# A change to a kernel

A Trainium2 kernel in raw Bass. Each change is traced through the code before it is run; then its result is given, and at the end why.

## The reference

~~~python
import numpy as np
import jax
import jax.numpy as jnp
def _softmax(x, axis=-1):
    return jax.nn.softmax(x, axis=axis)
def _gelu(x):
    return jax.nn.gelu(x, approximate=True)
def _silu(x):
    return jax.nn.silu(x)
def _sigmoid(x):
    return jax.nn.sigmoid(x)
def _layernorm(x, axis=-1, eps=1e-05):
    m = jnp.mean(x, axis=axis, keepdims=True)
    v = jnp.var(x, axis=axis, keepdims=True)
    return (x - m) / jnp.sqrt(v + eps)
def _scatter_add(tgt, idx, src, axis=0):
    return tgt.at[idx].add(src)
def _segment_sum(src, seg, n):
    return jax.ops.segment_sum(src, seg, n)
kernel_name = 'mk_gnn_ffn_d1_gnn_r32_56d0f5'
def setup_inputs(seed: int=0):
    np.random.seed(seed)
    _w = jnp.asarray
    def _rec_inputs():
        import jax
        import jax.numpy as jnp
        _gk = jax.random.key(seed)
        x = -0.0002117 + 1 * jax.random.normal(jax.random.fold_in(_gk, 1), (3125, 256), jnp.float32)
        _s = jax.random.randint(jax.random.fold_in(_gk, 2), (25000,), 0, 3125, jnp.int32)
        _d = jax.random.randint(jax.random.fold_in(_gk, 3), (25000,), 0, 3125, jnp.int32)
        _loop = jnp.arange(3125, dtype=jnp.int32)
        src = jnp.concatenate([_s, _d, _loop])
        dst = jnp.concatenate([_d, _s, _loop])
        _o = jnp.argsort(dst, stable=True)
        src = src[_o]
        dst = dst[_o]
        return (x, src, dst)
    x, src, dst = _rec_inputs()
    def _L0_gnn_setup():
        import jax, jax.numpy as jnp
        import numpy as np
        N_NODES = 3125
        N_EDGES = 50000
        NFEAT, NHID, NCLASS = (256, 512, 256)
        def _init_params(key):
            ks = jax.random.split(key, 8)
            s = 0.02
            p = {'W1a': jax.random.normal(ks[0], (NFEAT, NHID), jnp.float32) * s, 'b1a': jnp.zeros((NHID,), jnp.float32), 'W1b': jax.random.normal(ks[1], (NHID, NHID), jnp.float32) * s, 'b1b': jnp.zeros((NHID,), jnp.float32), 'W2a': jax.random.normal(ks[2], (NHID, NHID), jnp.float32) * s, 'b2a': jnp.zeros((NHID,), jnp.float32), 'W2b': jax.random.normal(ks[3], (NHID, NCLASS), jnp.float32) * s, 'b2b': jnp.zeros((NCLASS,), jnp.float32), 'eps1': jnp.zeros((), jnp.float32), 'eps2': jnp.zeros((), jnp.float32)}
            return p
        def _gin_agg(h, src, dst, eps, n_nodes):
            agg = jax.ops.segment_sum(h[src], dst, num_segments=n_nodes)
            return (1.0 + eps) * h + agg
        key = jax.random.key(seed)
        kx, ke, kp = jax.random.split(key, 3)
        x = jax.random.normal(kx, (N_NODES, NFEAT), jnp.float32)
        edge_index = jax.random.randint(ke, (2, N_EDGES), 0, N_NODES, jnp.int64)
        inp = {'x': x, 'edge_index': edge_index}
        inp.update(_init_params(kp))
        return inp
    _L0_gnn_all = _L0_gnn_setup()
    _L0_gnn_in = {k: v for k, v in _L0_gnn_all.items() if k in ('W1a', 'b1a', 'W1b', 'b1b', 'W2a', 'b2a', 'W2b', 'b2b', 'eps1', 'eps2')}
    del _L0_gnn_all
    def _L0_ffn_setup():
        import jax, jax.numpy as jnp
        import numpy as np
        B, S, D, E, H, K = (4, 128, 256, 8, 512, 2)
        key = jax.random.key(seed)
        ks = jax.random.split(key, 6)
        x = jax.random.normal(ks[0], (B, S, D), jnp.float32)
        Wg = jax.random.normal(ks[1], (D, E), jnp.float32) * 0.02
        bg = jnp.zeros((E,), jnp.float32)
        W1 = jax.random.normal(ks[2], (E, D, H), jnp.float32) * 0.02
        b1 = jnp.zeros((E, H), jnp.float32)
        W2 = jax.random.normal(ks[3], (E, H, D), jnp.float32) * 0.02
        b2 = jnp.zeros((E, D), jnp.float32)
        return {'x': x, 'Wg': Wg, 'bg': bg, 'W1': W1, 'b1': b1, 'W2': W2, 'b2': b2}
    _L0_ffn_all = _L0_ffn_setup()
    _L0_ffn_in = {k: v for k, v in _L0_ffn_all.items() if k in ('Wg', 'bg', 'W1', 'b1', 'W2', 'b2')}
    del _L0_ffn_all
    return {'x': x, 'src': src, 'dst': dst, 'L0_gnn_W1a': _L0_gnn_in['W1a'], 'L0_gnn_b1a': _L0_gnn_in['b1a'], 'L0_gnn_W1b': _L0_gnn_in['W1b'], 'L0_gnn_b1b': _L0_gnn_in['b1b'], 'L0_gnn_W2a': _L0_gnn_in['W2a'], 'L0_gnn_b2a': _L0_gnn_in['b2a'], 'L0_gnn_W2b': _L0_gnn_in['W2b'], 'L0_gnn_b2b': _L0_gnn_in['b2b'], 'L0_gnn_eps1': _L0_gnn_in['eps1'], 'L0_gnn_eps2': _L0_gnn_in['eps2'], 'L0_ffn_Wg': _L0_ffn_in['Wg'], 'L0_ffn_bg': _L0_ffn_in['bg'], 'L0_ffn_W1': _L0_ffn_in['W1'], 'L0_ffn_b1': _L0_ffn_in['b1'], 'L0_ffn_W2': _L0_ffn_in['W2'], 'L0_ffn_b2': _L0_ffn_in['b2']}
def reference(x, src, dst, L0_gnn_W1a, L0_gnn_b1a, L0_gnn_W1b, L0_gnn_b1b, L0_gnn_W2a, L0_gnn_b2a, L0_gnn_W2b, L0_gnn_b2b, L0_gnn_eps1, L0_gnn_eps2, L0_ffn_Wg, L0_ffn_bg, L0_ffn_W1, L0_ffn_b1, L0_ffn_W2, L0_ffn_b2):
    import jax
    import jax.numpy as jnp
    def _L0_gnn_ref(x, edge_index, W1a, b1a, W1b, b1b, W2a, b2a, W2b, b2b, eps1, eps2):
        import jax, jax.numpy as jnp
        import numpy as np
        N_NODES = 3125
        N_EDGES = 50000
        NFEAT, NHID, NCLASS = (256, 512, 256)
        def _init_params(key):
            ks = jax.random.split(key, 8)
            s = 0.02
            p = {'W1a': jax.random.normal(ks[0], (NFEAT, NHID), jnp.float32) * s, 'b1a': jnp.zeros((NHID,), jnp.float32), 'W1b': jax.random.normal(ks[1], (NHID, NHID), jnp.float32) * s, 'b1b': jnp.zeros((NHID,), jnp.float32), 'W2a': jax.random.normal(ks[2], (NHID, NHID), jnp.float32) * s, 'b2a': jnp.zeros((NHID,), jnp.float32), 'W2b': jax.random.normal(ks[3], (NHID, NCLASS), jnp.float32) * s, 'b2b': jnp.zeros((NCLASS,), jnp.float32), 'eps1': jnp.zeros((), jnp.float32), 'eps2': jnp.zeros((), jnp.float32)}
            return p
        def _gin_agg(h, src, dst, eps, n_nodes):
            agg = jax.ops.segment_sum(h[src], dst, num_segments=n_nodes)
            return (1.0 + eps) * h + agg
        src, dst = (edge_index[0], edge_index[1])
        n = x.shape[0]
        h = _gin_agg(x, src, dst, eps1, n)
        h = jax.nn.relu(h @ W1a + b1a)
        h = jax.nn.relu(h @ W1b + b1b)
        h = _gin_agg(h, src, dst, eps2, n)
        h = jax.nn.relu(h @ W2a + b2a)
        out = h @ W2b + b2b
        return out
    def _L0_ffn_ref(x, Wg, bg, W1, b1, W2, b2):
        import jax, jax.numpy as jnp
        import numpy as np
        B, S, D, E, H, K = (4, 128, 256, 8, 512, 2)
        Bv, Sv, Dv = x.shape
        gate_scores = x @ Wg + bg
        _, idx = jax.lax.top_k(gate_scores, K)
        mask = jax.nn.one_hot(idx, E, dtype=x.dtype).sum(axis=-2)
        xf = x.reshape(-1, Dv)
        mf = mask.reshape(-1, E)
        h = jax.nn.gelu(jnp.einsum('td,edh->teh', xf, W1) + b1[None], approximate=False)
        y = jnp.einsum('teh,ehd->ted', h, W2) + b2[None]
        out = jnp.einsum('ted,te->td', y, mf)
        return out.reshape(Bv, Sv, Dv)
    edge_index = jnp.stack([src, dst])
    x = x + _L0_gnn_ref(_layernorm(x, axis=-1), edge_index, L0_gnn_W1a, L0_gnn_b1a, L0_gnn_W1b, L0_gnn_b1b, L0_gnn_W2a, L0_gnn_b2a, L0_gnn_W2b, L0_gnn_b2b, L0_gnn_eps1, L0_gnn_eps2)
    x = x + _L0_ffn_ref(_layernorm(x, axis=-1)[None], L0_ffn_Wg, L0_ffn_bg, L0_ffn_W1, L0_ffn_b1, L0_ffn_W2, L0_ffn_b2)[0]
    return x
_drawn_inputs = setup_inputs
def setup_inputs(seed=0):
    import zlib
    import numpy as np
    out = dict(_drawn_inputs(seed))
    spreads = {'L0_gnn_b1a': (0.0, 0.1),
     'L0_gnn_b1b': (0.0, 0.1),
     'L0_gnn_b2a': (0.0, 0.1),
     'L0_gnn_b2b': (0.0, 0.1),
     'L0_ffn_bg': (0.0, 0.1),
     'L0_ffn_b1': (0.0, 0.282),
     'L0_ffn_b2': (0.0, 0.1)}
    factors = {}
    for name, (base, spread) in spreads.items():
        noise = np.random.default_rng([zlib.crc32(name.encode()), seed]).standard_normal(out[name].shape)
        drawn = base * np.exp(spread * noise) if base else spread * noise
        out[name] = jnp.asarray(drawn.astype(out[name].dtype))
    for name, factor in factors.items():
        out[name] = (out[name] * factor).astype(out[name].dtype)
    return out
~~~

## The kernel

This version passes the check below. Parts that the changes do not touch are left out, as marked.

~~~python
from contextlib import ExitStack
import concourse.bass as bass
from concourse import mybir
F32 = mybir.dt.float32
I32 = mybir.dt.int32
ALU = mybir.AluOpType
ACT = mybir.ActivationFunctionType
AX_X = mybir.AxisListType.X
ds = bass.ds
P = 128
LN_EPS = 1e-5
U = 9
R = 2 * U
GT = 5
G = 3
STEPS = 9
SB = 3
UB = 3
def gnn_moe_kernel(nc, x, src, dst, W1a, b1a, W1b, b1b, W2a, b2a, W2b, b2b, eps1, eps2,
                   Wg, bg, W1, b1, W2, b2, out):
    N, D = x.shape
    H = W1a.shape[1]
    E = Wg.shape[1]
    EDGES = src.shape[0]
    TILES = -(-N // P)
    FULL = N // P
    TAIL = N - FULL * P
    NP = TILES * P
    CHUNKS = -(-EDGES // P)
    EFULL = EDGES // P
    ETAIL = EDGES - EFULL * P
    ITEMS = CHUNKS + TILES
    TURNS = ITEMS // R
    GROUPS = TILES // GT
    GN = GT * P
    KD, KH = D // P, H // P
    BLK = 4
    EP = next(p for p in range(P, 0, -1) if EDGES % p == 0)
    EC = EDGES // EP
    BLOCKS = (2 * NP + E * (P - 1)) // P
    RB = TILES + 1
    BTURNS = BLOCKS // UB
    RW = D + 2
    assert ITEMS == TURNS * R + U and TILES == GROUPS * GT and ITEMS + R <= BLK * P and U % G == 0
    assert H == 512 and D == 256 and E == 8 and ETAIL > 0 and TAIL > 0 and EFULL == CHUNKS - 1
    assert BLOCKS == BTURNS * UB and TURNS + 2 <= P and BLOCKS <= 64
    with ExitStack() as ctx:
        def sb(name, shape, dt=F32):
            return ctx.enter_context(nc.sbuf_tensor(name, shape, dt))
        s = {}
        def S(name):
            if name not in s:
                s[name] = ctx.enter_context(nc.semaphore(name))
            return s[name]
        xn_d = nc.dram_tensor("xn_d", [NP, D], F32).ap()
        g_d = nc.dram_tensor("g_d", [NP, H], F32).ap()
        edges_d = nc.dram_tensor("edges_d", [CHUNKS + 1, 2 * P], I32).ap()
        tables_d = nc.dram_tensor("tables_d", [(BLK + 2) * P], I32).ap()
        rows_d = nc.dram_tensor("rows_d", [(E * RB + 1) * P, RW], F32).ap()
        y_d = nc.dram_tensor("y_d", [2 * NP + BLOCKS * P, D], F32).ap()
        xs = sb("xs", [P, TILES, D])
# ... lines 62 to 75 left out
        rows = late[:, 0:TILES * RW].rearrange("p (t r) -> p t r", t=TILES)
        block_cmp = late[:, TILES * RW:TILES * RW + 2 * BLOCKS * E].rearrange("p (k b e) -> p k b e", k=2, b=BLOCKS)
        ys = late[:, :].rearrange("p (k t d) -> p k t d", k=2, t=TILES)
# ... lines 79 to 88 left out
        xbT = flat[:, o:o + KD * P].rearrange("p (k n) -> p k n", k=KD); o += KD * P
        w_now = [flat[:, o + u * KD * H:o + (u + 1) * KD * H] for u in range(UB - 1)]; o += (UB - 1) * KD * H
# ... lines 91 to 107 left out
        before = sb("before", [P, P])
# ... lines 109 to 112 left out
        row_of = sb("row_of", [P, 1])
# ... lines 114 to 131 left out
        gates, top, first, second, either, at, total = parts[0:7]
# ... lines 133 to 136 left out
        slot_i = work[:, o + 2 * TILES:o + 4 * TILES].bitcast(I32).rearrange("p (k t) -> p k t", k=2)
# ... lines 138 to 145 left out
        w_now = [w.rearrange("p (k n) -> p k n", k=KD) for w in w_now]
        hbT = [hT[:, :, :], aT[:, :, :], stage[:, :].rearrange("p (k n) -> p k n", k=KH)]
        per_expert = sb("per_expert", [P, 5, E])
        blocks_i = sb("blocks_i", [P, E], I32)
        pad_slot = sb("pad_slot", [P, E], I32)
        block_expert = sb("block_expert", [P, BLOCKS])
        block_pos = sb("block_pos", [P, 2, BLOCKS])
        block_pos_i = sb("block_pos_i", [P, BLOCKS], I32)
        block_expert_i = sb("block_expert_i", [P, BLOCKS], I32)
        dest = sb("dest", [P, 3, BLOCKS])
        dest_i = sb("dest_i", [P, UB], I32)
        bank = [ctx.enter_context(nc.psum_tensor(f"bank{i}", [P, 512], F32)) for i in range(8)]
        sum_bank = [bank[b] for b in (0, 1, 2)]
        assert len(sum_bank) == SB and R % SB == 0 and STEPS == U
        NWEIGHTS = 13
# ... lines 161 to 166 left out
        stats_made, var_made, root_made, xn_made, xn_put = (
            S("stats_made"), S("var_made"), S("root_made"), S("xn_made"), S("xn_put"))
# ... lines 169 to 180 left out
        down_free = [S(f"down_free{L}") for L in range(2)]
# ... lines 182 to 186 left out
        picked, placed, slots_made, pads_made, blocks_made, scattered = (
            S("picked"), S("placed"), S("slots_made"), S("pads_made"), S("blocks_made"), S("scattered"))
        expert1_in, expert2_in, bias2_in = S("expert1_in"), S("expert2_in"), S("bias2_in")
        block_in = [S(f"block_in{u}") for u in range(UB)]
        bx_turned, bx_out, w_copied, bh, bg_out, by, by_out, dest_made = (
            S("bx_turned"), S("bx_out"), S("w_copied"), S("bh"), S("bg_out"), S("by"), S("by_out"), S("dest_made"))
        block_put = [S(f"block_put{u}") for u in range(UB)]
        ys_in = [S(f"ys_in{g}") for g in range(GROUPS)]
        first_added, summed, out_put = S("first_added"), S("summed"), S("out_put")
        dve = S("dve")
        def tile(a, t, n=1):
            return a[:, ds(t, n), :].rearrange("p t d -> p (t d)")
        block = ctx.enter_context(nc.Block())
        @block.sync
        def _(sp):
            sp.dma_start(dst_i, dst.rearrange("(p c) -> p c", p=EP)).then_inc(dst_in, 16)
            sp.dma_start(xs[:, 0:FULL, :], x[0:FULL * P, :].rearrange("(t p) d -> p t d", p=P)).then_inc(x_in, 16)
            sp.wait_ge(pad_made, 3)
            sp.dma_start(xs[0:TAIL, FULL, :], x[FULL * P:N, :]).then_inc(x_in, 16)
# ... lines 206 to 243 left out
            def put_tile(t, j):
                sp.wait_ge(down_free[0], t + 2)
                sp.dma_start(gd[ds(t, 1), :, :].rearrange("t p d -> (t p) d"), hb[:, j, :]).then_inc(g_put[j], 16)
# ... lines 247 to 257 left out
            sp.wait_ge(down[1], TILES)
            sp.dma_start(w2a_b2[:, 0:E * D], b2.rearrange("e d -> (e d)").rearrange("(a n) -> a n", a=1)
                         .to_broadcast([P, E * D])).then_inc(bias2_in, 16)
            def load_block(b, u):
                pos = sp.value_load(block_pos_i[0:1, ds(b, 1)], min_val=0, max_val=E * RB)
                sp.dma_start(xb[:, u, :], rows_d.rearrange("(b p) r -> b p r", p=P)[ds(pos, 1), :, :]
                             .rearrange("b p r -> (b p) r")).then_inc(block_in[u], 16)
            sp.wait_ge(blocks_made, 1)
            sp.wait_ge(scattered, 16 * (2 * TILES + E))
            sp.wait_ge(fill_put, 16)
            for u in range(UB):
                load_block(u, u)
            with sp.Fori(1, BTURNS) as n:
                for u in range(UB):
                    sp.wait_ge(bx_turned, n * UB + (u + 1 - UB))
                    sp.wait_ge(dest_made, n * UB + (u + 1 - UB))
                    load_block(n * UB + u, u)
            for u in range(UB):
                sp.wait_ge(block_put[u], 16 * BTURNS)
            for g in range(GROUPS):
                for k in range(2):
                    r0 = k * NP + g * GN
                    sp.dma_start(ys[:, k, g * GT:g * GT + GT, :],
                                 y_d[r0:r0 + GN, :].rearrange("(t p) d -> p t d", p=P)).then_inc(ys_in[g], 16)
            for g in range(GROUPS):
                sp.wait_ge(summed, g + 1)
                t0, t1 = g * GT, min(g * GT + GT, FULL)
                sp.dma_start(out[t0 * P:t1 * P, :].rearrange("(t p) d -> p t d", p=P), xs[:, t0:t1, :]).then_inc(out_put, 16)
            sp.dma_start(out[FULL * P:N, :], xs[0:TAIL, FULL, :]).then_inc(out_put, 16)
            sp.wait_ge(out_put, 16 * (GROUPS + 1))
        @block.gpsimd
        def _(pool):
            pool.memset(pad_rows[:, 0:P], 0).then_inc(pad_made, 1)
# ... lines 291 to 339 left out
            for g in range(GROUPS):
                pool.wait_ge(slots_made, g + 1)
                for t in range(g * GT, g * GT + GT):
                    for k in range(2):
                        pool.indirect_dma_start(rows_d[:, :], bass.IndirectOffsetOnAxis(slot_i[:, k, t:t + 1], 0),
                                                rows[:, t, :], None).then_inc(scattered, 16)
            pool.wait_ge(pads_made, 1)
            for e in range(E):
                pool.indirect_dma_start(rows_d[:, :], bass.IndirectOffsetOnAxis(pad_slot[:, e:e + 1], 0),
                                        fill[:, :], None).then_inc(scattered, 16)
            with pool.Fori(0, BTURNS) as n:
                for u in range(UB):
                    pool.wait_ge(by_out, n * UB + (u + 1))
                    pool.nop(nofuse=True)
                    pool.indirect_dma_start(y_d[:, :], bass.IndirectOffsetOnAxis(dest_i[:, u:u + 1], 0),
                                            yb[:, u, :], None).then_inc(block_put[u], 16)
        @block.scalar
        def _(act):
# ... lines 358 to 416 left out
                    act.wait_ge(xn2_turned, g * GT + (j + 1))
                    act.copy(gT[:, :, j * P:j * P + P],
                             bank[3 + (g * GT + j) % 2][:, 0:KD * P].rearrange("p (k n) -> p k n", k=KD)).then_inc(xn2_out, 1)
            def take_x(i):
                act.wait_ge(bx_turned, i + 1)
                act.copy(xbT, bank[3][:, 0:KD * P].rearrange("p (k n) -> p k n", k=KD)).then_inc(bx_out, 1)
            def gelu(i, u, first):
                e = act.value_load(block_expert_i[0:1, ds(i, 1)], min_val=0, max_val=E - 1)
                act.wait_ge(bh, i + 1)
                if not first:
                    act.wait_ge(by, i - 2)
                act.nop(nofuse=True)
                for k in range(KH):
                    act.activation(hbT[u][:, k, :], bank[u][:, k * P:k * P + P], ACT.Gelu,
                                   bias=b1_c[:, ds(e, 1), k:k + 1].rearrange("p e k -> p (e k)")).then_inc(bg_out, 1)
            act.wait_ge(blocks_made, 1)
            take_x(0)
            take_x(1)
            gelu(0, 0, True)
            for v in range(UB):
                take_x(v + 2)
                gelu(v + 1, (v + 1) % UB, v + 1 < UB)
            with act.Fori(1, BTURNS - 1) as n:
                for v in range(UB):
                    take_x(n * UB + (v + 2))
                    gelu(n * UB + (v + 1), (v + 1) % UB, False)
            take_x(BLOCKS - 1)
            gelu(BLOCKS - 2, 1, False)
            gelu(BLOCKS - 1, 2, False)
        @block.tensor
        def _(pe):
            pe.wait_ge(consts, 14)
# ... lines 449 to 455 left out
            def sum_item(L, n, s_, first):
                W = (D, H)[L]
# ... lines 458 to 561 left out
            def gate_group(g):
                if g:
                    pe.wait_ge(gate_out, g)
                for j in range(GT):
                    pe.wait_ge(xn2_out, g * GT + (j + 1))
                    for k in range(KD):
                        mm = pe.matmul(bank[6][:, j * E:j * E + E], gT[:, k, j * P:j * P + P], wg[:, k, :],
                                       start=(k == 0), stop=(k == KD - 1))
                mm.then_inc(gate_sum, 1)
            def place_group(g):
                pe.wait_ge(picked, g + 1)
                chosen = either[:, g * GT:g * GT + GT, :].rearrange("p t e -> p (t e)")
                pe.matmul(bank[0][:, 0:GT * E], before[:, :], chosen, start=True, stop=True).then_inc(placed, 1)
                pe.matmul(bank[1][:, 0:GT * E], ones[:, :], chosen, start=True, stop=True).then_inc(placed, 1)
# ... lines 576 to 580 left out
                place_group(g)
                if g + 1 < GROUPS:
                    gate_group(g + 1)
            def turn_x(i, u, n):
                pe.wait_ge(block_in[u], n * 16 + 16)
                for k in range(KD):
                    mm = pe.transpose(bank[3][:, k * P:k * P + P], xb[:, u, k * P:k * P + P], ident[:, :])
                mm.then_inc(bx_turned, 1)
            def first_product(i, u, first):
                pe.wait_ge(bx_out, i + 1)
                pe.wait_ge(w_copied, i + 1)
                if not first:
                    pe.wait_ge(bg_out, (i - 2) * KH)
                for m in range(KH):
                    for k in range(KD):
                        mm = pe.matmul(bank[u][:, m * P:m * P + P], w_now[u][:, k, m * P:m * P + P], xbT[:, k, :],
                                       start=(k == 0), stop=(k == KD - 1))
                mm.then_inc(bh, 1)
            def second_product(i, u, first):
                e = pe.value_load(block_expert_i[0:1, ds(i, 1)], min_val=0, max_val=E - 1)
                if not first:
                    pe.wait_ge(by_out, i - 2)
                for k in range(KH):
                    pe.wait_ge(bg_out, i * KH + (k + 1))
                    mm = pe.matmul(bank[5 + u][:, 0:D], hbT[u][:, k, :], we2[:, ds(e, 1), k, :].rearrange("p e n -> p (e n)"),
                                   start=(k == 0), stop=(k == KH - 1))
                mm.then_inc(by, 1)
            def step(n, v, first):
                i = n * UB + v
                first_product(i + 1, (v + 1) % UB, first and v + 1 < UB)
                turn_x(i + 2, (v + 2) % UB, n + (v + 2) // UB)
                second_product(i, v, first)
            pe.wait_ge(blocks_made, 1)
            pe.wait_ge(expert2_in, 16 * E)
            turn_x(0, 0, 0)
            first_product(0, 0, True)
            turn_x(1, 1, 0)
            for v in range(UB):
                step(0, v, True)
            with pe.Fori(1, BTURNS - 1) as n:
                for v in range(UB):
                    step(n, v, False)
            step(BTURNS - 1, 0, False)
            first_product(BLOCKS - 1, 2, False)
            second_product(BLOCKS - 2, 1, False)
            second_product(BLOCKS - 1, 2, False)
        @block.vector
        def _(v):
            made = [0]
            def then(ins):
                made[0] += 1
                ins.then_inc(dve, 1)
                v.wait_ge(dve, made[0])
# ... lines 634 to 672 left out
            then(v.tensor_tensor(chunk_, chunk_, past_, ALU.add))
            v.tensor_scalar(item_chunk_i[:, :], chunk_, float(CHUNKS), None, ALU.min).then_inc(chunk_ids, 1)
            then(v.tensor_scalar(first_node, tile_, float(P), None, ALU.mult))
            def statistics(made_sem, sources, base):
                with v.Fori(0, GROUPS) as g:
                    for j in range(GT):
                        v.bn_stats(tile(stats, g * GT + j), tile(sources, g * GT + j)).then_inc(made_sem, 1)
                v.wait_ge(made_sem, base + TILES)
            def rstd_of(roots, made_sem):
                veps, root, rec, quo, rstd = (ln[:, k, :] for k in range(5))
                mean, half_gap = mv[:, :, 0], mv[:, :, 1]
                st = [stats[:, :, k] for k in range(6)]
                v.tensor_tensor(mean, st[1], st[4], ALU.add)
                v.tensor_tensor(half_gap, st[1], st[4], ALU.subtract)
                then(v.tensor_tensor(veps, st[2], st[5], ALU.add))
                v.tensor_scalar(mean, mean, 0.5, None, ALU.mult)
                then(v.tensor_scalar(half_gap, half_gap, 0.5, None, ALU.mult))
                v.tensor_scalar(veps, veps, 1.0 / D, LN_EPS, ALU.mult, ALU.add)
                then(v.tensor_tensor(half_gap, half_gap, half_gap, ALU.mult))
                v.tensor_tensor(veps, veps, half_gap, ALU.add).then_inc(made_sem, 1)
                v.wait_ge(roots, 1)
                then(v.reciprocal(rec, root))
                then(v.tensor_tensor(quo, veps, rec, ALU.mult))
                then(v.tensor_tensor(quo, quo, root, ALU.add))
                then(v.tensor_scalar(quo, quo, 0.5, None, ALU.mult))
                then(v.reciprocal(rstd, quo))
# ... lines 699 to 719 left out
            def sources(L, i, s_):
                v.tensor_copy(idx[:, s_:s_ + G], src_col[:, ds(i, G)]).then_inc(idx_ready[L], 1)
# ... lines 722 to 769 left out
                            ALU.add).then_inc(residual_ready, 1)
            v.wait_ge(g_scaled, TILES)
            add_items(1)
            v.wait_ge(down_free[1], TILES + 1)
            statistics(stats_made, xs, TILES)
            rstd_of(x2_root, x2_var)
            def norm_group(g):
                if g == 0:
                    v.wait_ge(staged[1], TILES)
                for t in range(g * GT, g * GT + GT):
                    ins = v.tensor_scalar(rows[:, t, 0:D], xs[:, t, :], mv[:, t, 0:1], ln[:, 4, t:t + 1],
                                          ALU.subtract, ALU.mult)
                ins.then_inc(xn2_made, 1)
            def pick_group(g):
# ... lines 784 to 798 left out
                    ins = v.tensor_tensor(pick[:, ts, :], expert_id[:, :, :], top[:, ts, k:k + 1].to_broadcast([P, GT, E]),
                                          ALU.is_equal)
                then(ins)
                v.tensor_tensor(either[:, ts, :], first[:, ts, :], second[:, ts, :], ALU.add).then_inc(picked, 1)
            def place_group(g):
                ts = slice(g * GT, g * GT + GT)
                v.wait_ge(placed, 2 * g + 2)
                then(v.tensor_copy(total[:, ts, :], bank[1][:, 0:GT * E].rearrange("p (t e) -> p t e", e=E)))
                for e in range(E):
                    ins = v.tensor_tensor_scan(upto[:, g * GT + 1:g * GT + GT + 1, e], total[:, ts, e], total[:, ts, e],
                                               upto[:, g * GT, e:e + 1], ALU.add, ALU.bypass)
                then(ins)
                then(v.tensor_tensor(at[:, ts, :], bank[0][:, 0:GT * E].rearrange("p (t e) -> p t e", e=E), upto[:, ts, :],
                                     ALU.add))
                for pick in (first, second):
                    ins = v.tensor_tensor(pick[:, ts, :], pick[:, ts, :], at[:, ts, :], ALU.mult)
                then(ins)
                for k, pick in enumerate((first, second)):
                    ins = v.tensor_reduce(slot[:, k, ts], pick[:, ts, :], AX_X, ALU.add)
                then(ins)
                v.tensor_copy(slot_i[:, :, ts], slot[:, :, ts]).then_inc(slots_made, 1)
            then(v.tensor_copy(upto[:, 0, :], region[:, :]))
            norm_group(0)
            for g in range(GROUPS):
                if g + 1 < GROUPS:
                    norm_group(g + 1)
                pick_group(g)
                place_group(g)
            v.tensor_scalar(pad_slot[:, :], upto[:, TILES, :], row_of[:, :], None, ALU.add).then_inc(pads_made, 1)
            n_e, blocks_e, end_e, row_e, gap_e = (per_expert[:, k, :] for k in range(5))
            then(v.tensor_tensor(n_e, upto[:, TILES, :], region[:, :], ALU.subtract))
            then(v.tensor_scalar(blocks_i[:, :], n_e, float(P - 1), None, ALU.add))
            then(v.tensor_scalar(blocks_i[:, :], blocks_i[:, :], 7, None, ALU.arith_shift_right))
            then(v.tensor_copy(blocks_e, blocks_i[:, :]))
            then(v.tensor_tensor_scan(end_e, blocks_e, blocks_e, 0.0, ALU.add, ALU.bypass))
            v.tensor_scalar(row_e, end_e, float(P), None, ALU.mult)
            then(v.tensor_scalar(gap_e, blocks_e, -1.0, float(RB), ALU.mult, ALU.add))
            then(v.memset(gap_e[:, E - 1:E], float(E * RB)))
            for e in range(E):
                v.tensor_scalar(block_cmp[:, 0, :, e], block_row[:, :], row_e[:, e:e + 1], None, ALU.is_ge)
# ... lines 839 to 841 left out
            v.tensor_reduce(block_expert[:, :], block_cmp[:, 0, :, 0:E - 1], AX_X, ALU.add)
            then(v.tensor_reduce(block_pos[:, 0, :], block_cmp[:, 1, :, :], AX_X, ALU.add))
            v.tensor_copy(block_expert_i[:, :], block_expert[:, :])
            then(v.scalar_tensor_tensor(out=block_pos[:, 1, :], in0=block_row[:, :], scalar=1.0 / P, in1=block_pos[:, 0, :],
                                        op0=ALU.mult, op1=ALU.add))
            v.tensor_scalar(block_pos_i[:, :], block_pos[:, 1, :], float(E * RB), None, ALU.min).then_inc(blocks_made, 1)
            v.wait_ge(blocks_made, 1)
            def prepare(i, u, n, first):
                v.wait_ge(block_in[u], n * 16 + 16)
                node, expert = xb[:, u, D:D + 1], xb[:, u, D + 1:D + 2]
                v.tensor_scalar(dest[:, 0, ds(i, 1)], expert, block_expert[:, ds(i, 1)], float(NP), ALU.not_equal, ALU.mult)
                v.scalar_tensor_tensor(out=dest[:, 1, ds(i, 1)], in0=expert, scalar=0.0, in1=block_row[:, ds(i, 1)],
                                       op0=ALU.is_lt, op1=ALU.mult)
                v.tensor_copy(dest[:, 2, ds(i, 1)], node).then_inc(dest_made, 1)
                e = v.value_load(block_expert_i[0:1, ds(i, 1)], min_val=0, max_val=E - 1)
                if not first:
                    v.wait_ge(bh, i - 2)
                v.tensor_copy(w_now[u], we1[:, ds(e, 1), :, :].rearrange("p e k n -> p (e k) n")).then_inc(w_copied, 1)
            def take_y(i, u, n, first):
                e = v.value_load(block_expert_i[0:1, ds(i, 1)], min_val=0, max_val=E - 1)
                v.wait_ge(dest_made, i + 1)
                if first:
                    v.wait_ge(bias2_in, 16)
                else:
                    v.wait_ge(block_put[u], n * 16)
                v.scalar_tensor_tensor(out=dest_i[:, u:u + 1], in0=dest[:, 0, ds(i, 1)], scalar=dest[:, 1, ds(i, 1)],
                                       in1=dest[:, 2, ds(i, 1)], op0=ALU.add, op1=ALU.add)
                v.wait_ge(by, i + 1)
                v.tensor_tensor(yb[:, u, :], bank[5 + u][:, 0:D], tile(b2_all, e), ALU.add).then_inc(by_out, 1)
            v.wait_ge(expert1_in, 16)
            for u in range(UB):
                prepare(u, u, 0, True)
            for u in range(UB):
                prepare(u + UB, u, 1, False)
                take_y(u, u, 0, True)
            with v.Fori(1, BTURNS - 1) as n:
                for u in range(UB):
                    prepare(n * UB + (u + UB), u, n + 1, False)
                    take_y(n * UB + u, u, n, False)
            for u in range(UB):
                take_y(BLOCKS - UB + u, u, BTURNS - 1, False)
            for g in range(GROUPS):
                ts = slice(g * GT, g * GT + GT)
                v.wait_ge(ys_in[g], 32)
                v.tensor_tensor(xs[:, ts, :], xs[:, ts, :], ys[:, 0, ts, :], ALU.add).then_inc(first_added, 1)
                v.wait_ge(first_added, g + 1)
                v.tensor_tensor(xs[:, ts, :], xs[:, ts, :], ys[:, 1, ts, :], ALU.add).then_inc(summed, 1)
_INS = ['x', 'src', 'dst', 'L0_gnn_W1a', 'L0_gnn_b1a', 'L0_gnn_W1b', 'L0_gnn_b1b', 'L0_gnn_W2a', 'L0_gnn_b2a',
        'L0_gnn_W2b', 'L0_gnn_b2b', 'L0_gnn_eps1', 'L0_gnn_eps2', 'L0_ffn_Wg', 'L0_ffn_bg', 'L0_ffn_W1', 'L0_ffn_b1',
        'L0_ffn_W2', 'L0_ffn_b2']
def kernel(**inputs):
# ... lines 893 to 898 left out
    for name in _INS:
        a = _np.ascontiguousarray(inputs[name]).reshape(_np.shape(inputs[name]) or (1,))
        arrays[f"in_{name}_dram"] = a
        args.append(nc.dram_tensor(f"in_{name}_dram", a.shape, _mybir.dt.from_np(a.dtype), kind="ExternalInput").ap())
    shape = tuple(inputs["x"].shape)
    args.append(nc.dram_tensor("out_0_dram", shape, _mybir.dt.float32, kind="ExternalOutput").ap())
# ... lines 905 to 908 left out
~~~

## The check

Each version is built for the chip and then run in the instruction-level simulator with its race detector on. The run must end, and the outputs must be finite and agree with the reference within bounds. A version can fail by a data race, a semaphore race, a deadlock, NaN or inf, wrong values, a read of memory that it has not written, or a refusal by the build. The simulator fills memory that was never written with NaN and refuses most reads of bytes that still belong to an earlier tile.

## Change 1, to the kernel above

~~~diff
--- before.py
+++ after.py
@@ -37,9 +37,10 @@
     BLK = 4
     EP = next(p for p in range(P, 0, -1) if EDGES % p == 0)
     EC = EDGES // EP
-    BLOCKS = (2 * NP + E * (P - 1)) // P
+    BLOCKS = -(-(2 * N + E * (P - 1)) // (P * UB)) * UB
     RB = TILES + 1
     BTURNS = BLOCKS // UB
+    BTURNS_MIN = -(-2 * N // (P * UB))
     RW = D + 2
     assert ITEMS == TURNS * R + U and TILES == GROUPS * GT and ITEMS + R <= BLK * P and U % G == 0
     assert H == 512 and D == 256 and E == 8 and ETAIL > 0 and TAIL > 0 and EFULL == CHUNKS - 1
@@ -148,6 +149,9 @@
         per_expert = sb("per_expert", [P, 5, E])
         blocks_i = sb("blocks_i", [P, E], I32)
         pad_slot = sb("pad_slot", [P, E], I32)
+        turns = sb("turns", [P, 2])
+        turns_i = sb("turns_i", [P, 1], I32)
+        real = sb("real", [P, 1])
         block_expert = sb("block_expert", [P, BLOCKS])
         block_pos = sb("block_pos", [P, 2, BLOCKS])
         block_pos_i = sb("block_pos_i", [P, BLOCKS], I32)
@@ -196,6 +200,9 @@
         dve = S("dve")
         def tile(a, t, n=1):
             return a[:, ds(t, n), :].rearrange("p t d -> p (t d)")
+        def middle_turns(engine):
+            engine.wait_ge(blocks_made, 1)
+            return engine.value_load(turns_i[0:1, 0:1], min_val=BTURNS_MIN - 2, max_val=BTURNS - 2)
         block = ctx.enter_context(nc.Block())
         @block.sync
         def _(sp):
@@ -258,22 +265,24 @@
             sp.wait_ge(down[1], TILES)
             sp.dma_start(w2a_b2[:, 0:E * D], b2.rearrange("e d -> (e d)").rearrange("(a n) -> a n", a=1)
                          .to_broadcast([P, E * D])).then_inc(bias2_in, 16)
-            def load_block(b, u):
-                pos = sp.value_load(block_pos_i[0:1, ds(b, 1)], min_val=0, max_val=E * RB)
+            def load_block(m, c):
+                u = c % UB
+                pos = sp.value_load(block_pos_i[0:1, ds(m * UB + c, 1)], min_val=0, max_val=E * RB)
+                if c >= UB:
+                    sp.wait_ge(bx_turned, m * UB + (c + 1 - UB))
+                    sp.wait_ge(dest_made, m * UB + (c + 1 - UB))
                 sp.dma_start(xb[:, u, :], rows_d.rearrange("(b p) r -> b p r", p=P)[ds(pos, 1), :, :]
                              .rearrange("b p r -> (b p) r")).then_inc(block_in[u], 16)
-            sp.wait_ge(blocks_made, 1)
+            middle = middle_turns(sp)
             sp.wait_ge(scattered, 16 * (2 * TILES + E))
             sp.wait_ge(fill_put, 16)
             for u in range(UB):
-                load_block(u, u)
-            with sp.Fori(1, BTURNS) as n:
+                load_block(0, u)
+            with sp.Fori(0, middle + 1) as m:
                 for u in range(UB):
-                    sp.wait_ge(bx_turned, n * UB + (u + 1 - UB))
-                    sp.wait_ge(dest_made, n * UB + (u + 1 - UB))
-                    load_block(n * UB + u, u)
+                    load_block(m, UB + u)
             for u in range(UB):
-                sp.wait_ge(block_put[u], 16 * BTURNS)
+                sp.wait_ge(block_put[u], middle * 16 + 32)
             for g in range(GROUPS):
                 for k in range(2):
                     r0 = k * NP + g * GN
@@ -340,14 +349,16 @@
             for g in range(GROUPS):
                 pool.wait_ge(slots_made, g + 1)
                 for t in range(g * GT, g * GT + GT):
+                    n = P if t < FULL else TAIL
                     for k in range(2):
-                        pool.indirect_dma_start(rows_d[:, :], bass.IndirectOffsetOnAxis(slot_i[:, k, t:t + 1], 0),
-                                                rows[:, t, :], None).then_inc(scattered, 16)
+                        pool.indirect_dma_start(rows_d[:, :], bass.IndirectOffsetOnAxis(slot_i[0:n, k, t:t + 1], 0),
+                                                rows[0:n, t, :], None).then_inc(scattered, 16)
             pool.wait_ge(pads_made, 1)
             for e in range(E):
                 pool.indirect_dma_start(rows_d[:, :], bass.IndirectOffsetOnAxis(pad_slot[:, e:e + 1], 0),
                                         fill[:, :], None).then_inc(scattered, 16)
-            with pool.Fori(0, BTURNS) as n:
+            middle = middle_turns(pool)
+            with pool.Fori(0, middle + 2) as n:
                 for u in range(UB):
                     pool.wait_ge(by_out, n * UB + (u + 1))
                     pool.nop(nofuse=True)
@@ -417,32 +428,33 @@
                     act.wait_ge(xn2_turned, g * GT + (j + 1))
                     act.copy(gT[:, :, j * P:j * P + P],
                              bank[3 + (g * GT + j) % 2][:, 0:KD * P].rearrange("p (k n) -> p k n", k=KD)).then_inc(xn2_out, 1)
-            def take_x(i):
-                act.wait_ge(bx_turned, i + 1)
+            def take_x(m, c):
+                act.wait_ge(bx_turned, m * UB + (c + 1))
                 act.copy(xbT, bank[3][:, 0:KD * P].rearrange("p (k n) -> p k n", k=KD)).then_inc(bx_out, 1)
-            def gelu(i, u, first):
-                e = act.value_load(block_expert_i[0:1, ds(i, 1)], min_val=0, max_val=E - 1)
-                act.wait_ge(bh, i + 1)
-                if not first:
-                    act.wait_ge(by, i - 2)
+            def gelu(m, c):
+                u = c % UB
+                e = act.value_load(block_expert_i[0:1, ds(m * UB + c, 1)], min_val=0, max_val=E - 1)
+                act.wait_ge(bh, m * UB + (c + 1))
+                if c >= UB:
+                    act.wait_ge(by, m * UB + (c + 1 - UB))
                 act.nop(nofuse=True)
                 for k in range(KH):
                     act.activation(hbT[u][:, k, :], bank[u][:, k * P:k * P + P], ACT.Gelu,
                                    bias=b1_c[:, ds(e, 1), k:k + 1].rearrange("p e k -> p (e k)")).then_inc(bg_out, 1)
-            act.wait_ge(blocks_made, 1)
-            take_x(0)
-            take_x(1)
-            gelu(0, 0, True)
-            for v in range(UB):
-                take_x(v + 2)
-                gelu(v + 1, (v + 1) % UB, v + 1 < UB)
-            with act.Fori(1, BTURNS - 1) as n:
-                for v in range(UB):
-                    take_x(n * UB + (v + 2))
-                    gelu(n * UB + (v + 1), (v + 1) % UB, False)
-            take_x(BLOCKS - 1)
-            gelu(BLOCKS - 2, 1, False)
-            gelu(BLOCKS - 1, 2, False)
+            middle = middle_turns(act)
+            take_x(0, 0)
+            take_x(0, 1)
+            gelu(0, 0)
+            for c in range(UB):
+                take_x(0, c + 2)
+                gelu(0, c + 1)
+            with act.Fori(0, middle) as m:
+                for c in range(UB, 2 * UB):
+                    take_x(m, c + 2)
+                    gelu(m, c + 1)
+            take_x(middle, 2 * UB - 1)
+            gelu(middle, 2 * UB - 2)
+            gelu(middle, 2 * UB - 1)
         @block.tensor
         def _(pe):
             pe.wait_ge(consts, 14)
@@ -581,49 +593,51 @@
                 place_group(g)
                 if g + 1 < GROUPS:
                     gate_group(g + 1)
-            def turn_x(i, u, n):
-                pe.wait_ge(block_in[u], n * 16 + 16)
+            def turn_x(m, c):
+                u = c % UB
+                pe.wait_ge(block_in[u], m * 16 + (c // UB + 1) * 16)
                 for k in range(KD):
                     mm = pe.transpose(bank[3][:, k * P:k * P + P], xb[:, u, k * P:k * P + P], ident[:, :])
                 mm.then_inc(bx_turned, 1)
-            def first_product(i, u, first):
-                pe.wait_ge(bx_out, i + 1)
-                pe.wait_ge(w_copied, i + 1)
-                if not first:
-                    pe.wait_ge(bg_out, (i - 2) * KH)
-                for m in range(KH):
+            def first_product(m, c):
+                u = c % UB
+                pe.wait_ge(bx_out, m * UB + (c + 1))
+                pe.wait_ge(w_copied, m * UB + (c + 1))
+                if c >= UB:
+                    pe.wait_ge(bg_out, m * (UB * KH) + (c + 1 - UB) * KH)
+                for q in range(KH):
                     for k in range(KD):
-                        mm = pe.matmul(bank[u][:, m * P:m * P + P], w_now[u][:, k, m * P:m * P + P], xbT[:, k, :],
+                        mm = pe.matmul(bank[u][:, q * P:q * P + P], w_now[u][:, k, q * P:q * P + P], xbT[:, k, :],
                                        start=(k == 0), stop=(k == KD - 1))
                 mm.then_inc(bh, 1)
-            def second_product(i, u, first):
-                e = pe.value_load(block_expert_i[0:1, ds(i, 1)], min_val=0, max_val=E - 1)
-                if not first:
-                    pe.wait_ge(by_out, i - 2)
+            def second_product(m, c):
+                u = c % UB
+                e = pe.value_load(block_expert_i[0:1, ds(m * UB + c, 1)], min_val=0, max_val=E - 1)
+                if c >= UB:
+                    pe.wait_ge(by_out, m * UB + (c + 1 - UB))
                 for k in range(KH):
-                    pe.wait_ge(bg_out, i * KH + (k + 1))
+                    pe.wait_ge(bg_out, m * (UB * KH) + (c * KH + k + 1))
                     mm = pe.matmul(bank[5 + u][:, 0:D], hbT[u][:, k, :], we2[:, ds(e, 1), k, :].rearrange("p e n -> p (e n)"),
                                    start=(k == 0), stop=(k == KH - 1))
                 mm.then_inc(by, 1)
-            def step(n, v, first):
-                i = n * UB + v
-                first_product(i + 1, (v + 1) % UB, first and v + 1 < UB)
-                turn_x(i + 2, (v + 2) % UB, n + (v + 2) // UB)
-                second_product(i, v, first)
-            pe.wait_ge(blocks_made, 1)
+            def step(m, c):
+                first_product(m, c + 1)
+                turn_x(m, c + 2)
+                second_product(m, c)
+            middle = middle_turns(pe)
             pe.wait_ge(expert2_in, 16 * E)
-            turn_x(0, 0, 0)
-            first_product(0, 0, True)
-            turn_x(1, 1, 0)
-            for v in range(UB):
-                step(0, v, True)
-            with pe.Fori(1, BTURNS - 1) as n:
-                for v in range(UB):
-                    step(n, v, False)
-            step(BTURNS - 1, 0, False)
-            first_product(BLOCKS - 1, 2, False)
-            second_product(BLOCKS - 2, 1, False)
-            second_product(BLOCKS - 1, 2, False)
+            turn_x(0, 0)
+            first_product(0, 0)
+            turn_x(0, 1)
+            for c in range(UB):
+                step(0, c)
+            with pe.Fori(0, middle) as m:
+                for c in range(UB, 2 * UB):
+                    step(m, c)
+            step(middle, UB)
+            first_product(middle, 2 * UB - 1)
+            second_product(middle, 2 * UB - 2)
+            second_product(middle, 2 * UB - 1)
         @block.vector
         def _(v):
             made = [0]
@@ -673,8 +687,10 @@
             then(v.tensor_tensor(chunk_, chunk_, past_, ALU.add))
             v.tensor_scalar(item_chunk_i[:, :], chunk_, float(CHUNKS), None, ALU.min).then_inc(chunk_ids, 1)
             then(v.tensor_scalar(first_node, tile_, float(P), None, ALU.mult))
-            def statistics(made_sem, sources, base):
+            def statistics(made_sem, sources, base, ready=None):
                 with v.Fori(0, GROUPS) as g:
+                    if ready:
+                        v.wait_ge(ready, g * GT + (GT + 1))
                     for j in range(GT):
                         v.bn_stats(tile(stats, g * GT + j), tile(sources, g * GT + j)).then_inc(made_sem, 1)
                 v.wait_ge(made_sem, base + TILES)
@@ -770,8 +786,7 @@
                             ALU.add).then_inc(residual_ready, 1)
             v.wait_ge(g_scaled, TILES)
             add_items(1)
-            v.wait_ge(down_free[1], TILES + 1)
-            statistics(stats_made, xs, TILES)
+            statistics(stats_made, xs, TILES, ready=down_free[1])
             rstd_of(x2_root, x2_var)
             def norm_group(g):
                 if g == 0:
@@ -799,7 +814,11 @@
                     ins = v.tensor_tensor(pick[:, ts, :], expert_id[:, :, :], top[:, ts, k:k + 1].to_broadcast([P, GT, E]),
                                           ALU.is_equal)
                 then(ins)
-                v.tensor_tensor(either[:, ts, :], first[:, ts, :], second[:, ts, :], ALU.add).then_inc(picked, 1)
+                if g == GROUPS - 1:
+                    then(v.tensor_tensor(either[:, ts, :], first[:, ts, :], second[:, ts, :], ALU.add))
+                    v.tensor_scalar(either[:, FULL, :], either[:, FULL, :], real[:, :], None, ALU.mult).then_inc(picked, 1)
+                else:
+                    v.tensor_tensor(either[:, ts, :], first[:, ts, :], second[:, ts, :], ALU.add).then_inc(picked, 1)
             def place_group(g):
                 ts = slice(g * GT, g * GT + GT)
                 v.wait_ge(placed, 2 * g + 2)
@@ -817,6 +836,7 @@
                     ins = v.tensor_reduce(slot[:, k, ts], pick[:, ts, :], AX_X, ALU.add)
                 then(ins)
                 v.tensor_copy(slot_i[:, :, ts], slot[:, :, ts]).then_inc(slots_made, 1)
+            v.tensor_scalar(real[:, :], row_of[:, :], float(TAIL), None, ALU.is_lt)
             then(v.tensor_copy(upto[:, 0, :], region[:, :]))
             norm_group(0)
             for g in range(GROUPS):
@@ -826,12 +846,16 @@
                 place_group(g)
             v.tensor_scalar(pad_slot[:, :], upto[:, TILES, :], row_of[:, :], None, ALU.add).then_inc(pads_made, 1)
             n_e, blocks_e, end_e, row_e, gap_e = (per_expert[:, k, :] for k in range(5))
+            v.memset(turns[:, BTURNS_MIN % 2:BTURNS_MIN % 2 + 1], float(BTURNS_MIN - 2))
             then(v.tensor_tensor(n_e, upto[:, TILES, :], region[:, :], ALU.subtract))
             then(v.tensor_scalar(blocks_i[:, :], n_e, float(P - 1), None, ALU.add))
             then(v.tensor_scalar(blocks_i[:, :], blocks_i[:, :], 7, None, ALU.arith_shift_right))
             then(v.tensor_copy(blocks_e, blocks_i[:, :]))
             then(v.tensor_tensor_scan(end_e, blocks_e, blocks_e, 0.0, ALU.add, ALU.bypass))
             v.tensor_scalar(row_e, end_e, float(P), None, ALU.mult)
+            for n in range(BTURNS_MIN, BTURNS):
+                then(v.scalar_tensor_tensor(out=turns[:, (n + 1) % 2:(n + 1) % 2 + 1], in0=end_e[:, E - 1:E], scalar=float(n * UB),
+                                            in1=turns[:, n % 2:n % 2 + 1], op0=ALU.is_gt, op1=ALU.add))
             then(v.tensor_scalar(gap_e, blocks_e, -1.0, float(RB), ALU.mult, ALU.add))
             then(v.memset(gap_e[:, E - 1:E], float(E * RB)))
             for e in range(E):
@@ -842,44 +866,47 @@
             v.tensor_reduce(block_expert[:, :], block_cmp[:, 0, :, 0:E - 1], AX_X, ALU.add)
             then(v.tensor_reduce(block_pos[:, 0, :], block_cmp[:, 1, :, :], AX_X, ALU.add))
             v.tensor_copy(block_expert_i[:, :], block_expert[:, :])
+            v.tensor_copy(turns_i[:, :], turns[:, BTURNS % 2:BTURNS % 2 + 1])
             then(v.scalar_tensor_tensor(out=block_pos[:, 1, :], in0=block_row[:, :], scalar=1.0 / P, in1=block_pos[:, 0, :],
                                         op0=ALU.mult, op1=ALU.add))
             v.tensor_scalar(block_pos_i[:, :], block_pos[:, 1, :], float(E * RB), None, ALU.min).then_inc(blocks_made, 1)
             v.wait_ge(blocks_made, 1)
-            def prepare(i, u, n, first):
-                v.wait_ge(block_in[u], n * 16 + 16)
+            def prepare(m, c):
+                i, u = m * UB + c, c % UB
+                v.wait_ge(block_in[u], m * 16 + (c // UB + 1) * 16)
                 node, expert = xb[:, u, D:D + 1], xb[:, u, D + 1:D + 2]
                 v.tensor_scalar(dest[:, 0, ds(i, 1)], expert, block_expert[:, ds(i, 1)], float(NP), ALU.not_equal, ALU.mult)
                 v.scalar_tensor_tensor(out=dest[:, 1, ds(i, 1)], in0=expert, scalar=0.0, in1=block_row[:, ds(i, 1)],
                                        op0=ALU.is_lt, op1=ALU.mult)
                 v.tensor_copy(dest[:, 2, ds(i, 1)], node).then_inc(dest_made, 1)
                 e = v.value_load(block_expert_i[0:1, ds(i, 1)], min_val=0, max_val=E - 1)
-                if not first:
-                    v.wait_ge(bh, i - 2)
+                if c >= UB:
+                    v.wait_ge(bh, m * UB + (c + 1 - UB))
                 v.tensor_copy(w_now[u], we1[:, ds(e, 1), :, :].rearrange("p e k n -> p (e k) n")).then_inc(w_copied, 1)
-            def take_y(i, u, n, first):
+            def take_y(m, c):
+                i, u = m * UB + c, c % UB
                 e = v.value_load(block_expert_i[0:1, ds(i, 1)], min_val=0, max_val=E - 1)
-                v.wait_ge(dest_made, i + 1)
-                if first:
-                    v.wait_ge(bias2_in, 16)
-                else:
-                    v.wait_ge(block_put[u], n * 16)
+                v.wait_ge(dest_made, m * UB + (c + 1))
+                if c >= UB:
+                    v.wait_ge(block_put[u], m * 16 + (c // UB) * 16)
                 v.scalar_tensor_tensor(out=dest_i[:, u:u + 1], in0=dest[:, 0, ds(i, 1)], scalar=dest[:, 1, ds(i, 1)],
                                        in1=dest[:, 2, ds(i, 1)], op0=ALU.add, op1=ALU.add)
-                v.wait_ge(by, i + 1)
+                v.wait_ge(by, m * UB + (c + 1))
                 v.tensor_tensor(yb[:, u, :], bank[5 + u][:, 0:D], tile(b2_all, e), ALU.add).then_inc(by_out, 1)
+            middle = middle_turns(v)
             v.wait_ge(expert1_in, 16)
-            for u in range(UB):
-                prepare(u, u, 0, True)
-            for u in range(UB):
-                prepare(u + UB, u, 1, False)
-                take_y(u, u, 0, True)
-            with v.Fori(1, BTURNS - 1) as n:
-                for u in range(UB):
-                    prepare(n * UB + (u + UB), u, n + 1, False)
-                    take_y(n * UB + u, u, n, False)
-            for u in range(UB):
-                take_y(BLOCKS - UB + u, u, BTURNS - 1, False)
+            v.wait_ge(bias2_in, 16)
+            for c in range(UB):
+                prepare(0, c)
+            for c in range(UB):
+                prepare(0, c + UB)
+                take_y(0, c)
+            with v.Fori(0, middle) as m:
+                for c in range(UB, 2 * UB):
+                    prepare(m, c + UB)
+                    take_y(m, c)
+            for c in range(UB, 2 * UB):
+                take_y(middle, c)
             for g in range(GROUPS):
                 ts = slice(g * GT, g * GT + GT)
                 v.wait_ge(ys_in[g], 32)
~~~

### Trace

1. The hunks in order.
 - `BLOCKS` formula changed; `BTURNS_MIN` added.
 - New SBUF `turns` [P,2], `turns_i` [P,1] int32, `real` [P,1].
 - `middle_turns` waits `blocks_made` and loads `turns_i`.
 - sp: `load_block(m, c)`, run-time trip count, `block_put` waits with `middle`.
 - pool: token scatter of the tail tile cut to `0:n`; run-time trip count.
 - act and pe: indices rewritten as `m * UB + c`, run-time trip counts.
 - vector: `statistics` gets a per-group wait on `down_free[1]`; `either[:, FULL, :]` masked by `real`; `turns` computed; `prepare`/`take_y` reindexed; the `bias2_in` wait moved up.

2. Constants. N=3125 gives TILES=25, FULL=24, TAIL=53, NP=3200. The assert `TILES == GROUPS * GT` needs 5 groups of 5. Old BLOCKS: (6400+1016)//128 = 57. New BLOCKS: 7266/384 rounds up to 19, times 3 = 57. BTURNS=19. BTURNS_MIN: 6250/384 rounds up to 17. Every BLOCKS-shaped buffer keeps its size and `57 <= 64` holds. The new tensors add 16 bytes per partition of payload, so no space sum is needed.

3. Does `turns` hold the right number in the right column? The memset writes column 17%2=1 with 15. n=17 writes column 0 as (end>51)+column 1. n=18 writes column 1 as (end>54)+column 0. The copy reads column 19%2=1. The block total is at most floor(7266/128)=56, so `middle` is 15, 16 or 17 and the turns run are 17, 18 or 19, covering 51, 54 or 57 blocks. That covers `end` in each case. `end_e` is waited through `then` before the loop. The memset is followed by several `then` instructions on the same in-order vector queue before column 1 is read. `turns_i` is copied after the last `then`ed turn and before the instruction that raises `blocks_made`, with another waited `then` between. All five readers wait `blocks_made` first.

4. Do the run-time indices stay in range? Loop maxima with `middle`=17: sp m=17, c=5 gives 56; act in the loop m=16, c+1=6 gives 54; vector `prepare` m=16, c+3=8 gives 56; epilogues 17*3+5=56. All are below 57. `middle` is at least 15, so no loop is empty.

5. Do the rewritten waits match? For block i = 3m+c:
 - Old `by, i - 2` becomes 3m+c-2; `m * UB + (c + 1 - UB)` is the same.
 - Old `bg_out, (i - 2) * KH` becomes 12m+4(c-2); same.
 - `block_in[u]`: block i is slot u's load number m+c//3+1; the wait is 16 times that.
 - First trip, pe step(0,2): `first_product(0,3)` waits `bg_out` 4, `turn_x(0,4)` waits `block_in[1]` 32.
 - Loop m=0, c=3: `second_product` waits `by_out` 1.
 - Last, `middle`=15: step(15,3), then products of c=5, block 50, the 51st.
 - pool does `middle + 2` trips, so each `block_put[u]` ends at 16*(middle+2), equal to `middle * 16 + 32`.
 - `take_y` c=3, m=0 waits `block_put[0]` 16, the first store.
 Producers and consumers agree on all counts.

6. Can the earlier `bias2_in` wait hang the vector? sp issues that load after `down[1]` reaches TILES and before it waits for `blocks_made` or anything of the block phase. Vector raises `blocks_made` before waiting `bias2_in`. There is no cycle.

7. Does `statistics` read a residual tile early? Group g waits for 5g+6. `put_tile(t)` treats `down_free[0]` of t+2 as tile t finished, and tile 5g+4 then needs 5g+6. The last wait is 26 = TILES+1, the old one. The lines that raise `down_free[1]` are left out, so this closes only by that convention.

8. Is the mask consistent? `real` is `row_of < 53`. `pad_slot` adds `row_of` to a base slot, which makes it a partition number. `either` is made under `then`, masked in place, and then raises `picked`; `place_group` on pe waits `picked`. Counts in `total` and `upto` now exclude the 75 padding tokens, and the tail scatter sends `rows[0:53]` only. The padding lanes' slots are computed but not scattered. The indirect DMAs still number 2*TILES+E, so `scattered` reaches its target. Where `row_of` is made is left out; its first printed vector read moves earlier, next to the read of `region`.

9. Are all rows of the blocks in `rows_d` written? The fill scatter writes 128 rows from `upto[:, TILES, :]`, past the last real row of each expert, so the last partial block is complete. Blocks past `end` clamp to position `E * RB`, the fill block guarded by `fill_put`. These reads hold.

10. Who now writes every row of `y_d` that is read? The destination is `dest0 + dest1 + dest2`, with `node` in dest2 and NP in dest0 when the block's expert differs from the row's marker. A token of node q therefore lands at q and at NP+q. Before the change, the padding tokens carried their own places through the scatter, so rows 3125..3199 and 6325..6399 were covered. With `rows[0:n, t, :]`, n=53 for t=24, no token row of those nodes reaches `rows_d`.

11. Could fill rows cover them? `y_d` has 2*NP + BLOCKS*P rows. dest1 is a nonzero multiple of `block_row` only for a negative marker, which spreads fill rows by block into that extra part. The lines setting the fill row's fields are left out, but the extra `BLOCKS * P` rows serve nothing else. The only printed write to `y_d` is pool's indirect store. `fill_put` is one DMA (waited as 16), needed by sp before it loads blocks from `rows_d`; it is the fill block's write. No hunk initialises `y_d`.

12. Who reads the gap? sp still loads `y_d[r0:r0 + GN, :]` with GN=640. For g=4, k=0: rows 2560..3199; k=1: 5760..6399. Both include 75 never-written rows, which go to partitions 53..127 of `ys[:, k, 24, :]`. Vector then runs `xs[:, ts, :] + ys[:, 0, ts, :]` on all 128 partitions, with ts=20..24. The never-written bytes are NaN in the simulator, so lanes 53..127 of tile 24 become NaN in `xs`. The final store takes only `xs[0:TAIL, FULL, :]`, so the NaN stays out of `out`, but it appears on the way. It does not depend on timing or data.

13. Weighing. The trip counts, waits and indices close. The certain fault is the padding tokens' removal from the scatter while the final read of `y_d` still covers their rows. It is met at the last group's load and add on every schedule, and surfaces as NaN; a report as an unwritten read is second. The remaining route to a pass is a check indifferent to NaN outside the output, or a left-out write of `y_d`. The forecast is NaN on the way.

Verdict before the run: it produces NaN or inf (chance of passing: 13 in 100).

### Result

The version produced NaN or inf.

~~~text
NonfiniteError: y_d has 19200 nan elements, 11.71875%
~~~

## Trying a fix

Step 12 found it: group 4's load of `y_d` takes 640 rows by 256 columns, 163840 elements. The 75 unwritten padding rows hold 75 * 256 = 19200 of them, exactly 11.71875%. Both the load and the adds must stop at `TAIL` in tile `FULL`.

~~~diff
--- before.py
+++ after.py
@@ -201,4 +201,9 @@
         def tile(a, t, n=1):
             return a[:, ds(t, n), :].rearrange("p t d -> p (t d)")
+        def ys_parts(g):
+            found = [(P, g * GT, min(g * GT + GT, FULL))]
+            if g == GROUPS - 1:
+                found.append((TAIL, FULL, TILES))
+            return found
         def middle_turns(engine):
             engine.wait_ge(blocks_made, 1)
@@ -286,7 +291,8 @@
             for g in range(GROUPS):
                 for k in range(2):
-                    r0 = k * NP + g * GN
-                    sp.dma_start(ys[:, k, g * GT:g * GT + GT, :],
-                                 y_d[r0:r0 + GN, :].rearrange("(t p) d -> p t d", p=P)).then_inc(ys_in[g], 16)
+                    for n, t0, t1 in ys_parts(g):
+                        r0 = k * NP + t0 * P
+                        sp.dma_start(ys[0:n, k, t0:t1, :],
+                                     y_d[r0:r0 + (t1 - t0) * n, :].rearrange("(t p) d -> p t d", p=n)).then_inc(ys_in[g], 16)
             for g in range(GROUPS):
                 sp.wait_ge(summed, g + 1)
@@ -910,8 +916,11 @@
             for g in range(GROUPS):
                 ts = slice(g * GT, g * GT + GT)
-                v.wait_ge(ys_in[g], 32)
-                v.tensor_tensor(xs[:, ts, :], xs[:, ts, :], ys[:, 0, ts, :], ALU.add).then_inc(first_added, 1)
-                v.wait_ge(first_added, g + 1)
-                v.tensor_tensor(xs[:, ts, :], xs[:, ts, :], ys[:, 1, ts, :], ALU.add).then_inc(summed, 1)
+                v.wait_ge(ys_in[g], 32 * len(ys_parts(g)))
+                for k, added in enumerate((first_added, summed)):
+                    if k:
+                        v.wait_ge(first_added, g + 1)
+                    for n, t0, t1 in ys_parts(g):
+                        ins = v.tensor_tensor(xs[0:n, t0:t1, :], xs[0:n, t0:t1, :], ys[0:n, k, t0:t1, :], ALU.add)
+                    ins.then_inc(added, 1)
 _INS = ['x', 'src', 'dst', 'L0_gnn_W1a', 'L0_gnn_b1a', 'L0_gnn_W1b', 'L0_gnn_b1b', 'L0_gnn_W2a', 'L0_gnn_b2a',
         'L0_gnn_W2b', 'L0_gnn_b2b', 'L0_gnn_eps1', 'L0_gnn_eps2', 'L0_ffn_Wg', 'L0_ffn_bg', 'L0_ffn_W1', 'L0_ffn_b1',
~~~

The last group now reads rows 2560 to 3124 and 5760 to 6324 only, and the adds touch no unloaded lane. Four loads raise `ys_in[4]` to 64, which the vector waits for. Each sum's last add raises its semaphore, behind the full tiles' add in the same queue. No buffer grows. The main risk is a fault hidden until now, likely a race around `statistics` and `down_free[1]`, whose producers are left out. Chance of passing: 84 in 100.

The patched version passed the check.

The run confirms that nothing unwritten is read once the load and both adds stop at `TAIL` in tile `FULL`; it was not run on a chip. The patch cures the fault and keeps every part of the change. It gives up little: two more loads and two more adds, all in the last group. The race feared around `statistics`, a guess at left-out lines, was not reported.

## Why change 1 failed

The deciding rule is the check's: memory that was never written is NaN, and a DMA load that reads it as float32 stops the run, whether or not the values reach `out`.

In the starting kernel the same load was safe because the scatter sent all 128 rows of `rows[:, t, :]` in every tile. The padding tokens thus went through the blocks, and pool's indirect store wrote their rows of `y_d`.

On a chip, stale bytes would reach only lanes 53..127 of tile 24. The failing store already takes `xs[0:TAIL, FULL, :]`, and the Trainium skill says vector lanes are independent, so by the code only the checker objects (not run).

The trace in hindsight. The forecast was right. Steps 10 to 12 decided it, and they hold. The message places the stop at the `y_d` read, so the NaN in `xs` of step 12 was not reached. Step 11 rested on left-out lines for the fill row's fields and for `fill_put`; the 19200 missing elements settle that fill rows do not cover the 75 rows of the load that stopped the run. Step 7 rested on left-out residual lines, and step 8 on where `row_of` is made. The patched version keeps both and passes. No second fault showed.

To carry over. When a change stops scattering padding rows, find every later whole-tile read of the buffer those rows used to fill, and check that its row range shrinks to match or that something else writes those rows first. Under this check that holds even if the extra lanes are never output.
